# A change to a kernel

A Trainium2 kernel in raw Bass. Each change is traced through the code before it is run; then its result is given, and at the end why.

## The inputs

From the reference program:

~~~python
kernel_name = 'mk_macaron_d1_jaxref_r8_57dfd8'
~~~

The reference program's inputs, by name, type and shape:

~~~text
L0_attn_hidden_states: float32 [4, 1024, 128]
L0_attn_Wq: float32 [128, 128]
L0_attn_bq: float32 [128]
L0_attn_Wk: float32 [128, 128]
L0_attn_bk: float32 [128]
L0_attn_Wv: float32 [128, 128]
L0_attn_bv: float32 [128]
L0_attn_Wo: float32 [128, 128]
L0_attn_bo: float32 [128]
L0_ffn_gate_w: float32 [8, 128]
L0_ffn_w_gate: float32 [8, 512, 128]
L0_ffn_w_up: float32 [8, 512, 128]
L0_ffn_w_down: float32 [8, 128, 512]
~~~

## The kernel

This version passes the check below. Parts that the changes do not touch are left out, as marked.

~~~python
import numpy as np
import concourse.bass as bass
from concourse import mybir
from concourse.alu_op_type import AluOpType as ALU
from contextlib import ExitStack
F32 = mybir.dt.float32
BF16 = mybir.dt.bfloat16
I32 = mybir.dt.int32
ACT = mybir.ActivationFunctionType
AX = mybir.AxisListType
B, N, D = 4, 1024, 128
E, I = 8, 512
CAP = N // E * 2
H, HD = 16, 8
P = 128
CH = N // P
T = B * CH
IC = I // P
SH = CAP // P
HB = 2
HT = HB * CH
ROWS_H = HB * E
EPS = 1e-5
SCALE = float(HD) ** -0.5
G = 4
NQ = B * G
ROUNDS = 10
NF = 11 + ROUNDS
NIT = 4 * E
RUN = 2 * E
# ... lines 31 to 34 left out
def tables():
    place = {}
    for n in range(NF):
        place[divmod(3 + n, 4)] = ("f", 1, n)
    place[8, 0] = ("s", 0)
    for m in range(1, 5):
# ... lines 41 to 53 stand in the diff
    order += [place[at] for at in sorted(place) if at[0] >= RUN]
    side = {key: i for i, key in enumerate(order)}
    behind = {(8, 20): ("p", 0, 0), (8, 23): ("p", 0, 1), (12, 20): ("p", 1, 0), (12, 23): ("p", 1, 1),
              (14, 16): ("f", 2, 0), (14, 19): ("f", 2, 1), (14, 22): ("f", 2, 2), (14, 25): ("f", 2, 3),
              (14, 29): ("f", 2, 4)}
    ring, m = {}, 0
    for q in range(NQ):
# ... lines 61 to 67 left out
    for u, at in ((4, 22), (5, 28), (6, 36), (7, 40)):
        for i in range(4):
            window[divmod(at + i, 32)] = ("PR", u, i)
    win = {window[at]: i for i, at in enumerate(sorted(window))}
    return place, late, side, behind, ring, m, window, win
def program(nc, t, x1, out, zd, qk, vp, md, ud, dd, rd):
    ctx = ExitStack()
    with ctx:
# ... lines 76 to 79 left out
        def sem(name):
            return ctx.enter_context(nc.semaphore(name))
        place, late, side, behind, ring, RINGS, window, win = tables()
        X = sb("X", [P, T, D], F32)
# ... lines 84 to 86 left out
        Z = sb("Z", [P, HT, D], F32)
# ... lines 88 to 96 left out
        earlier = sb("earlier", [P, P], BF16)
# ... lines 98 to 135 left out
        onehot = sb("onehot", [P, HB, CH, CAP], BF16)
        row = sb("row", [P, HB * SH], F32)
        idx = [sb(f"idx{i}", [P, HB * SH], I32) for i in range(6)]
        idxo = [sb(f"idxo{i}", [P, HB * SH], I32) for i in range(6)]
        gain = [sb(f"gain{i}", [P, HB * SH], F32) for i in range(6)]
        xg = [sb(f"xg{i}", [P, HB * SH, D], F32) for i in range(2)]
        wg = [sb(f"wg{i}", [P, I], F32) for i in range(2)]
        wu = [sb(f"wu{i}", [P, I], F32) for i in range(2)]
        wd = [sb(f"wd{i}", [P, IC, D], F32) for i in range(2)]
# ... lines 145 to 147 left out
        wq = sb("wq", [P, 2, D], F32)
        wqT = sb("wqT", [P, 2, D], F32)
        wr = sb("wr", [P, 2, D], F32)
        bq = sb("bq", [P, 2], F32)
        br = sb("br", [P, 2], F32)
        wv = sb("wv", [P, D], F32)
        bvc = sb("bvc", [P, 1], F32)
        bvb = sb("bvb", [P, D], F32)
        wo = sb("wo", [P, D], F32)
        bo = sb("bo", [P, D], F32)
# ... lines 158 to 166 left out
        U = [sb(f"U{i}", [P, N], F32) for i in range(3)]
# ... lines 168 to 177 left out
        ye = Pt[:, 0, 1, :].rearrange("p (k d) -> p k d", d=D)
        ye = [ye[:, 0:4, :], ye[:, 4:8, :]]
        sg = Pt[:, 1, 0, :].rearrange("p (i n) -> p i n", i=2)
        hid = [Pt[:, 2 + i, :, :].rearrange("p a (b n) -> p (a b) n", b=2) for i in range(2)]
        pS = pb("pS", [P, 3, 512])
        pA = [pb(f"pA{i}", [P, 2, 512]) for i in range(2)]
        pO = pb("pO", [P, 512])
        pG = [pS[:, 0, :], pS[:, 1, :]]
# ... lines 186 to 191 stand in the diff
        s_x = [sem(f"x{b}") for b in range(B)]
        s_copy = sem("copy")
        s_fill = sem("fill")
        s_ve = sem("ve")
        s_sd = sem("sd")
        s_shift = sem("shift")
        s_zlo = sem("zlo")
        s_zhi = sem("zhi")
        s_zst = sem("zst")
        s_side = sem("side")
# ... lines 202 to 212 left out
        s_idx = sem("idx")
# ... lines 214 to 216 left out
        s_xt = sem("xt")
        s_gate = sem("gate")
        s_up = sem("up")
        s_silu = sem("silu")
        s_hid = sem("hid")
# ... lines 222 to 227 stand in the diff
        s_win = sem("win")
        s_winr = sem("winr")
        s_v = sem("v")
        s_vs = sem("vs")
        s_vst = sem("vst")
# ... lines 233 to 251 left out
        s_S = sem("S")
        s_exp = sem("exp")
        s_pv = sem("pv")
        s_U = sem("U")
# ... lines 256 to 265 left out
        def bank_of_use(key):
            return pA[ring[key] % 2][:, 0, :] if key in ring else sidebank
        def written(key):
            return (s_A, ring[key] + 1) if key in ring else (s_side, side[key] + 1)
        def was_read(key):
            return (s_Ar, ring[key] + 3) if key in ring else (s_room, side[key] + 1)
# ... lines 272 to 280 left out
        def batches(j):
            h = j // E % 2
            return 2 * h, 2 * h + 1
        def adds_before(j):
            return 256 * (j // RUN) + 32 * (j % E)
# ... lines 286 to 289 left out
        def _(sp):
# ... lines 291 to 294 left out
            def load_weights(j):
                if j >= 2:
                    sp.wait_ge(s_down, j - 1)
# ... lines 298 to 300 left out
                sp.dma_start(wd[p][:, :, :], t["w_down"][e].rearrange("(i p) d -> p i d", p=P)).then_inc(s_w[p], 16)
            def store_z(i):
                sp.wait_ge(s_zlo, i + 1)
                sp.wait_ge(s_zhi, i + 1)
# ... lines 305 to 320 left out
            for h in range(2):
                sp.dma_start(x1[h], t["x"][h * HB * N:(h + 1) * HB * N, :]).then_inc(s_copy, 16)
# ... lines 323 to 335 left out
            def store_values(b):
                if b < 2:
                    sp.wait_ge(*was_read(("s", 10 * b + 14)))
# ... lines 339 to 342 left out
            def load(q):
# ... lines 344 to 355 left out
                for op, dst, blocks in ((0, Qst[k], ((0, 0, 3), (3, 0, 2), (5, 0, 1))),
                                        (1, Kst[k], ((0, 0, 1), (1, 0, 1), (2, 0, 1), (3, 1, 1), (4, 1, 1), (5, 2, 1)))):
                    for r in range(2):
                        rows = qk[op][:, r].rearrange("q k (d j) n -> q (k d) (j n)", j=2)[q]
                        for block, part, n in blocks:
                            sp.dma_start(dst[64 * r + 8 * block:64 * r + 8 * (block + n), :, :].rearrange("p j n -> p (j n)"),
                                         rows[8 * part:8 * (part + n), :]).then_inc(s_ld[k], 16)
# ... lines 363 to 371 left out
            def store(q):
                k = q % 3
                sp.wait_ge(s_U, 2 * q + 3)
# ... lines 375 to 377 left out
            def load_results(b):
                end = min(G * (b + 1), NQ - 1)
                for k in range(3):
                    sp.wait_ge(s_ust[k], 16 + 128 * len(range(k, end, 3)))
                if b >= 2:
                    sp.wait_ge(*written(("p", b - 2, 1)))
                sp.dma_start(num[0:32 * (end - G * b), b % 2, :],
                             ud[b * G:end].rearrange("q h d n -> (q h d) n")).then_inc(s_nd[b % 2], 16)
                if b < B - 1:
                    sp.dma_start(dens[:, :], dd[b * G:end].rearrange("q h (s n) -> (q h s) n", n=P)).then_inc(s_nd[b % 2], 16)
# ... lines 388 to 398 left out
            def last_group(half):
                cols = slice(half * 512, (half + 1) * 512)
                sp.wait_ge(s_U, 2 * NQ + half)
                for a, kind in ((num, 0), (den, 1)):
                    for h in range(4):
                        sp.dma_start(a[96 + 8 * h:104 + 8 * h, 1, cols],
                                     U[(NQ - 1) % 3][32 * h + 8 * kind:32 * h + 8 * kind + 8, cols]).then_inc(s_nd[1 - half], 16)
            def write_out(b):
                sp.wait_ge(*was_read(("p", b, 1)))
# ... lines 408 to 410 left out
            for b in range(2):
                sp.wait_ge(s_scat[b], 256)
# ... lines 413 to 424 left out
            for b in range(2, B):
                sp.wait_ge(s_scat[b], 256)
# ... lines 427 to 438 left out
            for q in range(1, NQ):
# ... lines 440 to 442 left out
                if q + 2 < NQ:
# ... lines 444 to 447 left out
                if q + 1 < NQ:
# ... lines 449 to 465 left out
            for j in range(19, NIT):
                load_weights(j)
        @block.gpsimd
        def _(pool):
# ... lines 470 to 475 left out
            for n, (a, value) in enumerate(rows):
                GP.memset(a, value).then_inc(s_rows, 1)
                pool.wait_ge(s_rows, n + 1)
            def gather(j):
                p = j % 2
                if j % E == 0:
                    pool.wait_ge(s_zst, 32 * (j // E + 1))
                pool.wait_ge(s_idx, j + 1)
                if j >= 2:
                    pool.wait_ge(s_xtr, j - 1)
                pool.sem_inc(s_held, 1)
                for k in range(HB * SH):
                    pool.indirect_dma_start(
                        xg[p][:, k, :], None, zd[j // E % 2], bass.IndirectOffsetOnAxis(idx[j % 6][:, k:k + 1], 0)
                    ).then_inc(s_gath[p], 16)
            def scatter(j):
                acc = x1[j // E] if j < RUN else out
# ... lines 493 to 506 stand in the diff
                    ).then_inc(s_scat[batches(j)[k // SH]], 16)
            def gains(hh):
                v = vals[hh % 2][:, :, :, :].rearrange("p t e k -> p (t e) k")
                flat = lambda a: a[:, :, :].rearrange("p c r -> p (c r)")
                pool.wait_ge(s_const, 16 * 8)
# ... lines 512 to 515 left out
                GP.tensor_tensor(half[:, :, :], affc[:, :, :], halves[:, :, :], ALU.mult).then_inc(s_vals, 1)
# ... lines 517 to 532 left out
            def products(u):
                pool.wait_ge(s_winr, win["PR", u, 1] + 1)
                GP.tensor_tensor(scr[:, u % 2, :], scr[:, u % 2, :], cos[:, :], ALU.mult).then_inc(s_mul, 1)
                pool.wait_ge(s_winr, win["PR", u, 3] + 1)
                GP.tensor_tensor(scr[:, 2 + u % 2, :], scr[:, 2 + u % 2, :], sin[:, :], ALU.mult).then_inc(s_mul, 1)
            def maxima(q):
                pool.wait_ge(s_mx, q + 1)
                pool.wait_ge(s_mt, q + 1)
                GP.tensor_tensor(mparts[:, :, 0, :], mx[:, :, :], onesm[:, :, :], ALU.mult).then_inc(s_pool, 1)
# ... lines 542 to 544 left out
                GP.tensor_tensor(mparts[:, :, 1, :], mres[:, :, :], onesm[:, :, :], ALU.mult).then_inc(s_pool, 1)
                pool.wait_ge(s_pool, 3 * q + 3)
                GP.tensor_tensor(mparts[:, :, 2, :], mres[:, :, :], mparts[:, :, 1, :], ALU.subtract).then_inc(s_mp, 1)
            def add_bias(b):
                pool.wait_ge(s_zhi, B + b + 1)
# ... lines 550 to 552 left out
            def normalise(i):
                pool.wait_ge(s_shift, i + 1)
                pool.wait_ge(*turned(i - 2))
                pool.wait_ge(s_zst, 64)
                for n in range(CH):
                    r = i % B * CH + n
                    last = GP.tensor_scalar(Z[:, i % 2 * CH + n, :], X[:, r, :], mv[:, r, 0:1], rstd[:, r:r + 1],
                                            ALU.subtract, ALU.mult)
                    if n == CH // 2 - 1:
                        last.then_inc(s_zlo, 1)
                last.then_inc(s_zhi, 1)
            pool.wait_ge(s_fill, 2)
            gains(0)
            gather(0)
            gather(1)
            pool.wait_ge(s_aconst, 16 * 10)
            GP.tensor_tensor(bvb[:, :], ones[:, :], bvc[:, 0:1].to_broadcast([P, D]), ALU.mult).then_inc(s_bvb, 1)
            for it in range(RUN):
                if it + 2 < RUN:
                    gather(it + 2)
# ... lines 573 to 576 left out
            scatter(RUN - 1)
# ... lines 578 to 600 left out
            def context(b):
                pool.wait_ge(s_nd[b % 2], 32 * (b // 2 + 1))
                pool.wait_ge(s_den[b % 2], 256 * (b // 2 + 1))
                GP.tensor_tensor(num[:, b % 2, :], num[:, b % 2, :], den[:, b % 2, :], ALU.mult).then_inc(s_ctx, 1)
            for q in range(1, NQ):
# ... lines 606 to 612 left out
                if q == 13:
                    normalise(8)
                    normalise(9)
                if q == 14:
                    gains(2)
# ... lines 618 to 629 stand in the diff
            for b in range(B):
                pool.wait_ge(s_scat[b], 512)
        @block.scalar
        def _(act):
            S = nc.scalar
# ... lines 635 to 652 stand in the diff
                    act.wait_ge(*written(key))
                    S.activation(ZT[:, n * 512:(n + 1) * 512], sidebank, ACT.Copy).then_inc(s_room, 1)
                elif n == 4:
                    act.wait_ge(*was_read(key))
                    S.activation(lexp[:, :, :], lsub[:, :, :], ACT.Exp).then_inc(s_lexp, 1)
                elif n < 7:
                    act.wait_ge(*written(key))
                    S.activation(affT[:, (n - 5) * 512:(n - 4) * 512], sidebank, ACT.Copy).then_inc(s_room, 1)
# ... lines 661 to 677 left out
            def setup(m):
                key = ("s", m)
                if 1 <= m < 5:
                    act.wait_ge(*written(key))
                    S.activation(ZT[:, (m - 1) * 512:m * 512], sidebank, ACT.Copy).then_inc(s_room, 1)
                elif m >= 5 and (m - 5) % 5 == 4:
                    u = (m - 5) // 5
                    act.wait_ge(*written(key))
                    values_out(u, sidebank).then_inc(s_room, 1)
                    high(u)
            def between(it, k):
                key = place.get((it, k))
# ... lines 690 to 693 left out
                if (it, k) == (0, 0):
                    deviation(2)
                    deviation(3)
                if (it, k) == (0, 1):
                    normalise(2)
                if (it, k) == (0, 2):
                    normalise(3)
                if (it, k) == (9, 3):
                    deviation(4)
                    deviation(5)
                if (it, k) == (10, 0):
                    normalise(4)
                if (it, k) == (10, 2):
                    normalise(5)
                if (it, k) == (12, 2):
# ... lines 709 to 720 stand in the diff
                    act.wait_ge(s_up, 4 * (j - 1))
                S.activation(xt[:, j % 2, :], pT, ACT.Copy).then_inc(s_xt, 1)
            def expert(it):
                last = it + 1 in (RUN, NIT)
                for u in range(IC):
                    n = 4 * it + u
                    act.wait_ge(s_gate, n + 1)
                    if n >= 2:
                        act.wait_ge(s_hid, n - 1)
# ... lines 730 to 735 left out
                    if u == 2:
                        if not last:
                            turn_tokens(it + 1)
                        between(it, 3)
                between(it, 4)
            deviation(0)
            normalise(0, 4)
            deviation(1)
            normalise(1, 4)
# ... lines 745 to 748 left out
            turn_tokens(0)
            for it in range(RUN):
# ... lines 751 to 769 left out
            deviation(6)
            deviation(7)
            act.wait_ge(s_sd, 8)
            S.activation(warm[:, :], sd[:, 0:8], ACT.Exp)
            normalise(6)
# ... lines 775 to 806 left out
            act.nop().then_inc(s_U, 1)
            def result(q, half):
                k = q % 3
                act.wait_ge(s_pv, 16 * q + 8 * half + 12)
                act.wait_ge(s_ust[k], 128 * (q // 3) + 16)
                S.activation(U[k][:, half * 512:(half + 1) * 512], pO[:, :], ACT.Copy).then_inc(s_U, 1)
            def group(q):
                k = q % 3
                for s in range(16):
                    for j in range(2):
                        act.wait_ge(s_S, 32 * q + 2 * s + j + 1)
                        act.wait_ge(s_pv, 16 * q + s + 1)
# ... lines 819 to 825 left out
                        if 4 * s + 2 * j + 2 == TURN and q + 1 < NQ:
# ... lines 827 to 837 left out
                    if q == 12 and s == 1:
                        deviation(8)
                        deviation(9)
                        act.wait_ge(s_sd, 10)
                        S.activation(warm[:, :], sd[:, 0:8], ACT.Exp)
                    if q == 13 and s == 11:
# ... lines 844 to 854 stand in the diff
        def _(pe):
            M = nc.tensor
            done = [0]
            def open_bank(key):
                if key in ring:
# ... lines 860 to 866 left out
            def front(hh, n):
                bank, sem = open_bank(("f", hh, n))
                i = 2 * hh + (n // 2 if n < 4 else 0) + (4 if hh >= 2 else 0)
                if n < 4:
                    pe.wait_ge((s_zlo, s_zhi)[n % 2], i + 1)
                    for k in range(4):
                        last = M.transpose(bank[:, k * P:(k + 1) * P], Z[:, 4 * n + k, :], ident[:, :])
                elif n == 4:
                    pe.wait_ge(*was_read(("f", hh, 3)))
                    for k in range(HT):
                        last = M.matmul(bank[:, k * E:(k + 1) * E], ZT[:, k * P:(k + 1) * P], gate_t[:, :], start=True, stop=True)
                elif n < 7:
                    if n == 5:
                        pe.wait_ge(s_aff, hh + 1)
                    for k in range(4):
                        last = M.matmul(bank[:, k * P:(k + 1) * P], aff[:, 4 * (n - 5) + k, :, :].rearrange("p j r -> p (j r)"),
                                        ident[:, :], start=True, stop=True)
                elif n == 7:
                    pe.wait_ge(s_affc, hh + 1)
                    for k in range(4):
                        last = M.matmul(bank[32 * k:32 * k + 32, 0:P], affc[:, 2 * k:2 * k + 2, :].rearrange("p c r -> p (c r)"), ident[:, :],
                                        start=True, stop=True, tile_position=(0, 32 * k))
                elif n < 8 + ROUNDS:
                    pe.wait_ge(s_cnt, (ROUNDS + 2) * hh + n - 7)
                    last = M.matmul(bank[:, 0:1], same_try[:, :], passed[:, :], start=True, stop=True)
                elif n == 8 + ROUNDS:
                    pe.wait_ge(s_cnt, (ROUNDS + 2) * hh + ROUNDS + 1)
                    M.matmul(bank[:, 0:1], same_row[:, :], cgt[:, :], start=True, stop=True)
                    last = M.matmul(bank[:, 1:2], earlier[:, :], ceq[:, :], start=True, stop=True)
                elif n == 9 + ROUNDS:
                    pe.wait_ge(s_cnt, (ROUNDS + 2) * hh + ROUNDS + 2)
                    last = M.matmul(bank[:, 0:1], earlier[:, :], csel[:, :], start=True, stop=True)
                else:
                    pe.wait_ge(s_slotp, hh + 1)
                    last = M.matmul(bank[:, 0:P], slotp[:, :], identb[:, :], start=True, stop=True)
                last.then_inc(sem, 1)
            def project(op, w, a, bank):
                return M.matmul(bank, w[:, op, :], ZT[:, a * 512:(a + 1) * 512], start=True, stop=True)
# ... lines 905 to 910 left out
            def setup(m):
# ... lines 912 to 919 left out
                elif m < 5:
                    pe.wait_ge((s_zhi, s_zlo)[m % 2], 4 + (m - 1) // 2 + 1)
                    for k in range(4):
                        last = M.transpose(bank[:, k * P:(k + 1) * P], Z[:, 4 * (m - 1) + k, :], ident[:, :])
                else:
                    u, i = divmod(m - 5, 5)
                    if i == 0:
                        pe.wait_ge(*was_read(("s", 2 * (u // 2) + 2)))
# ... lines 928 to 932 left out
            def project_out(b, g):
                bank, sem = open_bank(("p", b, g))
                pe.wait_ge(s_ctx, b + 1 if b < 3 else b + 1 + g)
                for k in range(4):
                    last = M.matmul(bank[:, k * D:(k + 1) * D], num[:, b % 2, (4 * g + k) * P:(4 * g + k + 1) * P], wo[:, :],
                                    start=True, stop=True)
                last.then_inc(sem, 1)
            def use(key):
                if key[0] == "f":
                    front(key[1], key[2])
                elif key[0] == "s":
                    setup(key[1])
                else:
                    project_out(key[1], key[2])
            def between(it, k):
                if (it, k) in place:
                    use(place[it, k])
            def compact(j):
                if j:
                    pe.wait_ge(s_idx, j)
                if j % E == 0:
                    pe.wait_ge(s_vals, 6 * (j // E + 1))
                for b in range(HB):
                    pe.wait_ge(s_onehot, 2 * j + b + 1)
                    for s in range(SH):
                        for c in range(CH):
                            last = M.matmul(pI[:, (b * SH + s) * 5:(b * SH + s + 1) * 5],
                                            onehot[:, b, c, s * P:(s + 1) * P], vals[j // E % 2][:, c * HB + b, j % E, :],
                                            start=(c == 0), stop=(c == CH - 1))
                last.then_inc(s_comp, 1)
            def turn_tokens(j):
                pe.wait_ge(s_gath[j % 2], 64 * (j // 2 + 1))
                if j:
                    pe.wait_ge(s_xt, j)
                for k in range(4):
                    last = M.transpose(pT[:, k * P:(k + 1) * P], xg[j % 2][:, k, :], ident[:, :])
                last.then_inc(s_xtr, 1)
            def gate_up(it, u):
                p, n = it % 2, 4 * it + u
                if u == 0:
                    pe.wait_ge(s_xt, it + 1)
                    pe.wait_ge(s_w[p], 48 * (it // 2 + 1))
                if n >= 2:
                    pe.wait_ge(s_hid, n - 1)
                M.matmul(pG[u % 2], wg[p][:, u * P:(u + 1) * P], xt[:, p, :], start=True, stop=True).then_inc(s_gate, 1)
                M.matmul(pU[u % 2], wu[p][:, u * P:(u + 1) * P], xt[:, p, :], start=True, stop=True).then_inc(s_up, 1)
            def down(j, ks):
                p = j % 2
                if ks[0] == 0:
                    pe.wait_ge(s_hid, 4 * j + 4)
                    if j:
                        pe.wait_ge(s_ye, j)
                for k in ks:
                    for i in range(IC):
                        last = M.matmul(pY[:, k * D:(k + 1) * D], hid[p][:, i, k * P:(k + 1) * P], wd[p][:, i, :],
# ... lines 988 to 1004 stand in the diff
                if not last:
                    turn_tokens(it + 1)
# ... lines 1007 to 1016 stand in the diff
            pe.wait_ge(s_const, 16 * 8)
            for n in range(8, NF):
                front(0, n)
            compact(0)
            compact(1)
            turn_tokens(0)
            for it in range(RUN):
                expert(it)
            def piece(q, a):
                k, j, c, half = q % 3, a // 16, (a // 2) % 8, a % 2
                pe.wait_ge(s_Ar, ring[q, a] + 1)
                for r in range(2):
                    last = M.matmul(pA[ring[q, a] % 2][:, r, :], Qst[k][64 * r:64 * r + 48, j, c * P:(c + 1) * P],
                                    Kst[k][64 * r:64 * r + 48, j, half * 512:(half + 1) * 512], start=True, stop=True)
                last.then_inc(s_A, 1)
                if (q, a) in behind:
                    use(behind[q, a])
            def turn_maxima(q, bank):
                pe.wait_ge(s_mp, q)
                return M.transpose(pS[0:96, bank, 0:64].bitcast(BF16), mparts[:, :, :, :].rearrange("p h t c -> p (h t c)"),
                                   identb[:, :])
            def window_use(key):
# ... lines 1039 to 1042 left out
                if key[0] == "T":
                    g = key[1]
                    pe.wait_ge((s_zlo, s_zhi)[g % 2], 7 + g // 2)
                    for k in range(4):
                        last = M.transpose(bank[:, k * P:(k + 1) * P], Z[:, 4 * g + k, :], ident[:, :])
# ... lines 1048 to 1065 left out
            pe.wait_ge(s_hid, 4 * RUN)
            pe.wait_ge(s_idx, RUN)
            pe.wait_ge(s_xt, RUN)
            pe.wait_ge(s_ye, RUN)
            pe.wait_ge(*was_read(("s", 24)))
# ... lines 1071 to 1082 left out
            pe.nop().then_inc(s_pv, 4)
            def values(q, s, a):
                k = q % 3
                if a == 0:
                    pe.wait_ge(s_exp, 64 * q + 4 * s + 6)
                    if s % 8 == 0:
                        pe.wait_ge(s_U, 2 * q + s // 8 + 1)
                cols = slice(256 * a, 256 * a + 256)
                for h in range(4):
                    last = M.matmul(pO[32 * h:32 * h + 16, cols], Vst[k][:, s % 8, h, :],
# ... lines 1093 to 1095 left out
                if a:
                    last.then_inc(s_pv, 1)
            def group(q):
                k = q % 3
                pe.wait_ge(s_mrow[k], 32 * (q // 3) + 32)
                ahead = [(q + 1, a) for a in range(EARLY, 32)] if q + 1 < NQ else []
                if q + 2 < NQ:
                    ahead += [(q + 2, a) for a in range(EARLY)]
                for s in range(16):
# ... lines 1105 to 1107 left out
                    for j in range(2):
                        n = 4 * s + 2 * j
                        pe.wait_ge(s_exp, 64 * q + (n + 2 if n == TURN else n + 1))
                        for r in range(2):
                            last = M.matmul(pS[:, bank_of(k, n + r), :], Kst[k][64 * r:64 * r + ROWS, j, (s % 8) * P:(s % 8 + 1) * P],
                                            Qst[k][64 * r:64 * r + ROWS, j, (s // 8) * 512:(s // 8 + 1) * 512], start=True, stop=True)
                        last.then_inc(s_S, 1)
                        if n + 2 == TURN and q + 1 < NQ:
                            pe.wait_ge(s_exp, 64 * q + TURN)
                            turn_maxima(q + 2, (65 * k + TURN) % 3).then_inc(s_mt, 1)
                        for item in items[j:j + 1]:
                            piece(*item)
                        if s >= 2:
                            values(q, s - 2, j)
                        elif q:
# ... lines 1123 to 1142 stand in the diff
        def _(dve):
            V = nc.vector
            chain = [0]
            def mark(ins):
                chain[0] += 1
# ... lines 1148 to 1151 left out
            def moments(i):
                if i < B:
                    dve.wait_ge(s_x[i], 16)
                elif i < 2 * B:
                    dve.wait_ge(s_x[i % B], 32)
                else:
                    dve.wait_ge(*was_read(("p", i % B, 1)))
                ts = range(i % B * CH, (i % B + 1) * CH)
                for n in ts:
                    last = V.bn_stats(stats[:, n % CH, :], X[:, n, :])
                link(last)
                for n in ts:
                    last = V.bn_aggr(mv[:, n, :], stats[:, n % CH, :])
                link(last)
                V.tensor_scalar(veps[:, tiles(i)], mv[:, tiles(i), 1], EPS, None, ALU.add).then_inc(s_ve, 1)
            def scale_and_shift(i):
                dve.wait_ge(s_sd, i + 1)
                link(V.reciprocal(rstd[:, tiles(i)], sd[:, tiles(i)]))
                V.scalar_tensor_tensor(shift[:, tiles(i)], mv[:, tiles(i), 0], -1.0, rstd[:, tiles(i)], ALU.mult, ALU.mult).then_inc(s_shift, 1)
# ... lines 1171 to 1179 left out
            def front(hh, n):
# ... lines 1181 to 1196 left out
                elif n == 7:
                    V.tensor_copy(affE[:, :], bank[:, 0:P]).then_inc(signal_read(key), 1)
                    dve.wait_ge(s_const, 16 * 8)
                    dve.wait_ge(*was_read(key))
                    compare(0, digits[:, 0:1])
                elif n < 8 + ROUNDS:
                    r = n - 8
                    V.tensor_scalar(step[:, :], bank[:, 0:1], float(1 << (3 * (ROUNDS - 1 - r))), None, ALU.mult).then_inc(signal_read(key), 1)
                    dve.wait_ge(*was_read(key))
# ... lines 1206 to 1208 left out
                    else:
                        link(V.tensor_tensor(thr[:, :], thr[:, :], step[:, :], ALU.bitwise_or))
                        at = thr[:, :].bitcast(F32)
                        V.tensor_scalar(gt[:, :], affE[:, :], at, None, ALU.is_gt, ALU.add, accum_out=cgt[:, :])
                        V.tensor_scalar(eq[:, :], affE[:, :], at, None, ALU.is_equal, ALU.add, accum_out=ceq[:, :]).then_inc(s_cnt, 1)
                elif n == 8 + ROUNDS:
                    V.tensor_scalar(need[:, :], bank[:, 0:1], -1.0, float(CAP), ALU.mult, ALU.add)
                    V.tensor_copy(eqoff[:, :], bank[:, 1:2]).then_inc(signal_read(key), 1)
                    dve.wait_ge(*was_read(key))
                    link(V.tensor_tensor_scan(eqrank[:, :], ones[:, :], eq[:, :], eqoff[:, :], ALU.mult, ALU.add))
                    link(V.scalar_tensor_tensor(seleq[:, :], eqrank[:, :], need[:, :], eq[:, :], ALU.is_le, ALU.mult))
                    V.scalar_tensor_tensor(sel[:, :], gt[:, :], 1.0, seleq[:, :], ALU.mult, ALU.add,
                                           accum_out=csel[:, :]).then_inc(s_cnt, 1)
                elif n == 9 + ROUNDS:
                    V.tensor_copy(seloff[:, :], bank[:, 0:1]).then_inc(signal_read(key), 1)
                    dve.wait_ge(*was_read(key))
                    link(V.tensor_tensor_scan(rank[:, :], ones[:, :], sel[:, :], seloff[:, :], ALU.mult, ALU.add))
                    V.tensor_tensor(slotp[:, :], rank[:, :], sel[:, :], ALU.mult).then_inc(s_slotp, 1)
                else:
                    V.tensor_scalar(slotT[hh % 2][:, :, :].rearrange("p t e -> p (t e)"), bank[:, 0:P], -1.0, None,
                                    ALU.add).then_inc(signal_read(key), 1)
                    dve.wait_ge(*was_read(key))
            def affinities(hh):
# ... lines 1232 to 1235 left out
                for b in range(HB):
                    ts = slice(b * CH, (b + 1) * CH)
                    last = V.tensor_tensor(aff[:, :, :, b * E:(b + 1) * E],
                                           lexp[:, ts, :].unsqueeze(2).to_broadcast([P, CH, 8, E]),
                                           lrec[:, ts].unsqueeze(2).unsqueeze(3).to_broadcast([P, CH, 8, E]), ALU.mult)
                last.then_inc(s_aff, 1)
                for b in range(HB):
                    ts = slice(b * CH, (b + 1) * CH)
                    last = V.tensor_tensor(affc[:, :, b * E:(b + 1) * E], lexp[:, ts, :],
                                           lrec[:, ts].unsqueeze(2).to_broadcast([P, CH, E]), ALU.mult)
                last.then_inc(s_affc, 1)
            def onehots(j, quarter):
                b, e = quarter // 2, j % E
                for c in range(4 * (quarter % 2), 4 * (quarter % 2) + 4):
                    last = V.tensor_scalar(onehot[:, b, c, :], slots[:, :], slotT[j // E % 2][:, c * HB + b, e:e + 1], None,
                                           ALU.is_equal)
                if quarter % 2:
                    last.then_inc(s_onehot, 1)
            def pick(j):
                r = j % 6
                dve.wait_ge(s_comp, j + 1)
                if j >= 6:
                    for b in batches(j - 6):
                        dve.wait_ge(s_scat[b], adds_before(j - 6) + 32)
                picked = pI[:, 0:5 * HB * SH].rearrange("p (k f) -> p k f", f=5)
                V.reduce_sum(gain[r][:, :], picked[:, :, 2:5], AX.X)
                V.reduce_sum(row[:, :], picked[:, :, 0:2], AX.X).then_inc(s_row, 1)
                dve.wait_ge(s_row, j + 1)
                V.tensor_copy(idx[r][:, :], row[:, :]).then_inc(s_idx, 1)
                if j >= NIT - E:
                    V.tensor_scalar(idxo[r][:, :], row[:, :], float(HB * N), None, ALU.add)
            def outputs(j):
                dve.wait_ge(s_down, j + 1)
                if j >= 2:
                    for b in batches(j - 2):
                        dve.wait_ge(s_scat[b], adds_before(j - 2) + 32)
# ... lines 1272 to 1277 stand in the diff
                dve.wait_ge(s_up, n + 1)
                if u == 0 and it >= 2:
                    dve.wait_ge(s_down, it - 1)
                V.tensor_tensor(hid[it % 2][:, u, :], sg[:, u % 2, :], pU[u % 2], ALU.mult).then_inc(s_hid, 1)
            def setup(m):
                key = ("s", m)
                if m == 0:
                    dve.wait_ge(*written(key))
                    V.tensor_copy(wr[:, :, :].rearrange("p o d -> p (o d)"), sidebank[:, 0:2 * D])
                    V.tensor_copy(br[:, :], sidebank[:, 256:258])
                    V.tensor_tensor(bo[:, :], bo[:, :], sidebank[:, 384:512], ALU.add).then_inc(s_room, 1)
                    dve.wait_ge(*was_read(key))
# ... lines 1290 to 1292 left out
                u, i = divmod(m - 5, 5)
# ... lines 1294 to 1301 left out
                V.scalar_tensor_tensor(scr[:, 2 * (i // 2) + u % 2, cols], sidebank, bias[:, op:op + 1], angle[:, cols],
                                       ALU.add, ALU.mult).then_inc(s_room, 1)
                if i == 3:
                    dve.wait_ge(*was_read(key))
# ... lines 1306 to 1323 left out
            def context(b, half):
                cols = slice(half * 512, (half + 1) * 512)
                V.tensor_tensor(num[:, b % 2, cols], num[:, b % 2, cols], den[:, b % 2, cols], ALU.mult).then_inc(s_ctx, 1)
            def use(key):
                if key[0] == "f":
                    front(key[1], key[2])
                elif key[0] == "s":
                    setup(key[1])
                else:
                    add_to_x(key[1], key[2])
            def between(it, k):
                key = place.get((it, k))
                if key:
                    use(key)
                if (it, k) == (0, 1):
                    scale_and_shift(2)
                    scale_and_shift(3)
                if (it, k) == (9, 2):
                    moments(4)
                    moments(5)
                if (it, k) == (9, 4):
                    scale_and_shift(4)
                    scale_and_shift(5)
                if (it, k) == (12, 1):
                    rest(0)
                if (it, k) == (12, 3):
                    lowest(0)
                if (it, k) == (13, 2):
# ... lines 1352 to 1359 stand in the diff
                    if k == 2:
                        dve.wait_ge(s_nd[0], 192)
                    invert(3, 2 * k)
# ... lines 1363 to 1372 stand in the diff
                quarters = it + 3 < end and it + 3 not in (8, 24)
                hidden(it, 0)
                between(it, 0)
                if not first and it + 2 < end and it + 2 not in (8, 24):
                    onehots(it + 2, 3)
                hidden(it, 1)
# ... lines 1379 to 1402 stand in the diff
            def all_onehots(j):
                for quarter in range(4):
                    onehots(j, quarter)
            def first_experts(j):
                for n in (j, j + 1):
                    all_onehots(n)
                    pick(n)
                all_onehots(j + 2)
            moments(0)
            scale_and_shift(0)
            for n in range(4):
                last = V.tensor_scalar(Z[:, n, :], X[:, n, :], mv[:, n, 0:1], rstd[:, n:n + 1], ALU.subtract, ALU.mult)
            last.then_inc(s_zlo, 1)
            moments(1)
            scale_and_shift(1)
            for n in range(CH, CH + 4):
                last = V.tensor_scalar(Z[:, n, :], X[:, n, :], mv[:, n, 0:1], rstd[:, n:n + 1], ALU.subtract, ALU.mult)
            last.then_inc(s_zlo, 1)
            dve.wait_ge(s_fill, 2)
            for n in range(NF):
                front(0, n)
            first_experts(0)
            moments(2)
# ... lines 1426 to 1432 stand in the diff
                V.reduce_max(mx2[:, k, 2 * j:2 * j + 2, c, half], pA[ring[q, a] % 2][:, :, :], AX.X).then_inc(s_Ar, 1)
            def largest(q):
                dve.wait_ge(s_Ar, ring[q, 31] + 3)
                dve.wait_ge(s_mt, q + 1)
                V.tensor_tensor(mx[:, :, :], mx2[:, q % 3, :, :, 0], mx2[:, q % 3, :, :, 1], ALU.max).then_inc(s_mx, 1)
            def among(q, a):
                if (q, a) in behind:
                    use(behind[q, a])
                if (q, a) == (0, 12):
                    moments(6)
                if (q, a) == (0, 13):
                    moments(7)
                if (q, a) == (0, 16):
                    scale_and_shift(6)
                    scale_and_shift(7)
                at = {(0, 30): 4, (1, 3): 5, (1, 13): 6, (1, 18): 7}.get((q, a))
                if at:
                    dve.wait_ge(s_mul, 2 * (at - 3))
                    add_products(at)
# ... lines 1452 to 1458 left out
                if (q, a) == (9, 2):
                    moments(8)
                if (q, a) == (13, 2):
                    moments(9)
                if (q, a) == (13, 20):
                    scale_and_shift(8)
                    scale_and_shift(9)
                if (q, a) == (15, 6):
                    affinities(2)
            dve.nop().then_inc(s_Ar, 2)
            for q in range(NQ):
                for a in range(32):
                    piece(q, a)
# ... lines 1472 to 1484 stand in the diff
    row, eighth = p % ROWS_H, p // ROWS_H
    same = row[:, None] == row[None, :]
    token = np.zeros((P, CH, HB, E, 5), np.float32)
    token[..., 0] = p[:, None, None, None]
    token[..., 1] = (np.arange(CH) * P)[None, :, None, None] + (np.arange(HB) * N)[None, None, :, None]
# ... lines 1490 to 1497 left out
    first = p[p // 2 % 2 == 0]
    turn[first + 2, first] = -1.0
    turn[first, first + 2] = 1.0
# ... lines 1501 to 1515 left out
def kernel(**inputs):
# ... lines 1517 to 1519 left out
    arrays = {
        "x": inputs["L0_attn_hidden_states"].reshape(B * N, D),
# ... lines 1522 to 1529 left out
        "bv": inputs["L0_attn_bv"].reshape(D, 1),
# ... lines 1531 to 1545 left out
~~~

## The check

Each version is built for the chip and then run in the instruction-level simulator with its race detector on. The run must end, and the outputs must be finite and agree with the reference within bounds. A version can fail by a data race, a semaphore race, a deadlock, NaN or inf, wrong values, a read of memory that it has not written, or a refusal by the build. The simulator fills memory that was never written with NaN and refuses most reads of bytes that still belong to an earlier tile.

## Change 1, to the kernel above

~~~diff
--- before.py
+++ after.py
@@ -41,13 +41,14 @@
         place[10, m] = ("s", m)
     for m in range(5, 25):
         place[divmod(39 + m, 4)] = ("s", m)
-    place[16, 2], place[16, 3] = ("f", 3, 0), ("f", 3, 1)
-    place[17, 0], place[17, 1] = ("p", 3, 0), ("p", 3, 1)
-    for n in range(2, NF):
-        place[divmod(70 + n, 4)] = ("f", 3, n)
+    place[16, 4], place[17, 0] = ("p", 3, 0), ("p", 3, 1)
+    for n in range(NF):
+        place[divmod(89 + n, 5)] = ("f", 3, n)
     late = {}
-    for i, key in enumerate([("p", 2, 0), ("p", 2, 1)] + [("f", 2, n) for n in range(5, NF)]):
-        late[32 * (NQ - 2) + 20 + 2 * i] = key
+    for n, at in zip(range(5, NF), (20, 21, 23) + tuple(range(26, 47, 2)) + (49, 52)):
+        late[32 * (NQ - 2) + at] = ("f", 2, n)
+    late[32 * (NQ - 2) + 54] = ("p", 2, 0)
+    late[32 * (NQ - 2) + 63] = ("p", 2, 1)
     order = [("f", 0, n) for n in range(NF)]
     order += [place[at] for at in sorted(place) if at[0] < RUN]
     order += [late[at] for at in sorted(late)]
@@ -186,6 +187,7 @@
         pU = [pS[:, 2, :], pO[:, :]]
         pI, pT = pA[0][:, 0, :], pA[0][:, 1, :]
         sidebank, pY = pA[1][:, 0, :], pA[1][:, 1, :]
+        last_bank = [pY, pT, pI, sidebank]
         s_early = sem("early")
         s_const = sem("const")
         s_aconst = sem("aconst")
@@ -222,6 +224,8 @@
         s_down = sem("down")
         s_held = sem("held")
         s_ye = sem("ye")
+        s_part = sem("part")
+        s_scaled = sem("scaled")
         s_scat = [sem(f"scat{b}") for b in range(B)]
         s_bvb = sem("bvb")
         s_wr = sem("wr")
@@ -493,14 +497,19 @@
                 rows = idxo if j >= NIT - E else idx
                 if j == 0:
                     pool.wait_ge(s_copy, 32)
-                pool.wait_ge(s_ye, j + 1)
+                if j % RUN < RUN - 1:
+                    pool.wait_ge(s_ye, j + 1)
                 for b in batches(j):
                     if j >= RUN and j % E == 0:
                         pool.wait_ge(s_out[b], 16)
                     if adds_before(j):
                         pool.wait_ge(s_scat[b], adds_before(j))
-                pool.sem_inc(s_held, 1)
+                if j % RUN < RUN - 1:
+                    pool.sem_inc(s_held, 1)
                 for k in range(HB * SH):
+                    if j % RUN == RUN - 1:
+                        pool.wait_ge(*((s_scaled, 3 * (j // RUN) + k + 1) if k < 3 else (s_ye, j + 1)))
+                        pool.sem_inc(s_held, 1)
                     pool.indirect_dma_start(
                         acc, bass.IndirectOffsetOnAxis(rows[j % 6][:, k:k + 1], 0),
                         ye[j % 2][:, k, :], None, compute_op=ALU.add
@@ -618,12 +627,10 @@
             gather(RUN)
             gather(RUN + 1)
             for it in range(RUN, NIT):
-                if it + 2 < NIT and it != 22:
+                if it + 2 < NIT:
                     gather(it + 2)
                 if it > RUN:
                     scatter(it - 1)
-                if it == 22:
-                    gather(it + 2)
                 if it == 19:
                     gains(3)
             scatter(NIT - 1)
@@ -635,18 +642,19 @@
             def deviation(i):
                 act.wait_ge(s_ve, i + 1)
                 S.activation(sd[:, tiles(i)], veps[:, tiles(i)], ACT.Sqrt).then_inc(s_sd, 1)
-            def normalise(i, first=0):
+            def normalise(i, first=0, end=CH):
                 act.wait_ge(s_shift, i + 1)
-                if i >= 2:
+                if i >= 2 and not first:
                     act.wait_ge(*turned(i - 2))
                     if i in (2, 3, 4, 5, 10, 11):
                         act.wait_ge(s_zst, 32 * min(i // 2, 3))
-                for n in range(first, CH):
+                for n in range(first, end):
                     r = i % B * CH + n
                     last = S.activation(Z[:, i % 2 * CH + n, :], X[:, r, :], ACT.Identity, bias=shift[:, r:r + 1], scale=rstd[:, r:r + 1])
                     if n == CH // 2 - 1:
                         last.then_inc(s_zlo, 1)
-                last.then_inc(s_zhi, 1)
+                if end == CH:
+                    last.then_inc(s_zhi, 1)
             def front(hh, n):
                 key = ("f", hh, n)
                 if n < 4:
@@ -709,12 +717,17 @@
                     middle(0)
                 if (it, k) == (13, 3):
                     middle(1)
-                if (it, k) == (16, 1):
-                    normalise(10)
-                if (it, k) == (17, 2):
+                if (it, k) == (17, 1):
+                    deviation(10)
                     deviation(11)
                 if (it, k) == (17, 3):
-                    normalise(11)
+                    normalise(10, 0, 4)
+                if (it, k) == (17, 4):
+                    normalise(10, 4)
+                if (it, k) == (18, 0):
+                    normalise(11, 0, 4)
+                if (it, k) == (18, 1):
+                    normalise(11, 4)
             def turn_tokens(j):
                 act.wait_ge(s_xtr, j + 1)
                 if j >= 2:
@@ -844,11 +857,11 @@
                         front(2, 4)
             for q in range(NQ):
                 group(q)
+            act.wait_ge(s_pv, 16 * NQ + 1)
+            turn_tokens(RUN)
             result(NQ - 1, 1)
-            deviation(10)
-            act.wait_ge(s_sd, 11)
+            act.wait_ge(s_sd, 10)
             S.activation(warm[:, :], sd[:, 0:8], ACT.Silu)
-            turn_tokens(RUN)
             for it in range(RUN, NIT):
                 expert(it)
         @block.tensor
@@ -988,17 +1001,32 @@
                                         start=(i == 0), stop=(i == IC - 1))
                 if ks[-1] == 3:
                     last.then_inc(s_down, 1)
+            def last_down(j):
+                p = j % 2
+                pe.wait_ge(s_ye, j)
+                pe.wait_ge(s_xt, j + 1)
+                pe.wait_ge(s_idx, j + 1)
+                pe.wait_ge(*was_read(("s", 24) if j < RUN else ("f", 3, NF - 1)))
+                for i in range(IC):
+                    pe.wait_ge(s_hid, 4 * j + i + 1)
+                    for k in range(4):
+                        last = M.matmul(last_bank[k][:, 0:D], hid[p][:, i, k * P:(k + 1) * P], wd[p][:, i, :],
+                                        start=(i == 0), stop=(i == IC - 1))
+                        if i == IC - 1:
+                            last.then_inc(s_part if k < 3 else s_down, 1)
             def expert(it):
                 first, last = it in (0, RUN), it + 1 in (RUN, NIT)
                 gate_up(it, 0)
                 between(it, 0)
+                if it == RUN:
+                    pe.wait_ge(s_U, 2 * NQ + 1)
                 gate_up(it, 1)
                 if not first:
                     down(it - 1, (0, 1))
                 between(it, 1)
                 if not first:
                     down(it - 1, (2, 3))
-                if it % RUN < RUN - 2 and it != 22:
+                if it % RUN < RUN - 2:
                     compact(it + 2)
                 between(it, 2)
                 gate_up(it, 2)
@@ -1007,10 +1035,8 @@
                 between(it, 3)
                 gate_up(it, 3)
                 between(it, 4)
-                if it == 22:
-                    compact(it + 2)
                 if last:
-                    down(it, (0, 1, 2, 3))
+                    last_down(it)
             pe.wait_ge(s_early, 16 * 2)
             for n in range(8):
                 front(0, n)
@@ -1123,20 +1149,21 @@
                             values(q - 1, 14 + s, j)
                         at = 32 * q + 2 * s + j
                         if at in late:
-                            if late[at] == ("p", 2, 0):
+                            if late[at] == ("f", 2, 5):
                                 pe.wait_ge(s_Ar, RINGS + 2)
                             use(late[at])
-                        if at == 32 * NQ - 4:
+                        if at == 32 * (NQ - 2) + 57:
                             compact(RUN)
+                        if at == 32 * (NQ - 2) + 61:
+                            compact(RUN + 1)
             for q in range(NQ):
                 group(q)
             for s in (14, 15):
                 for a in range(2):
                     values(NQ - 1, s, a)
-            compact(RUN + 1)
-            turn_tokens(RUN)
+                if s == 14:
+                    turn_tokens(RUN)
             pe.wait_ge(s_exp, 64 * NQ + 2)
-            pe.wait_ge(s_U, 2 * NQ + 1)
             for it in range(RUN, NIT):
                 expert(it)
         @block.vector
@@ -1272,6 +1299,13 @@
                 for k in range(HB * SH):
                     last = V.tensor_scalar(ye[j % 2][:, k, :], pY[:, k * D:(k + 1) * D], gain[j % 6][:, k:k + 1], None, ALU.mult)
                 last.then_inc(s_ye, 1)
+            def last_outputs(j):
+                for b in batches(j - 2):
+                    dve.wait_ge(s_scat[b], adds_before(j - 2) + 32)
+                for k in range(HB * SH):
+                    dve.wait_ge(*((s_part, 3 * (j // RUN) + k + 1) if k < 3 else (s_down, j + 1)))
+                    V.tensor_scalar(ye[j % 2][:, k, :], last_bank[k][:, 0:D], gain[j % 6][:, k:k + 1], None,
+                                    ALU.mult).then_inc(s_scaled if k < 3 else s_ye, 1)
             def hidden(it, u):
                 n = 4 * it + u
                 dve.wait_ge(s_silu, n + 1)
@@ -1352,8 +1386,6 @@
                     rest(1)
                 if (it, k) == (14, 0):
                     lowest(1)
-                if (it, k) == (16, 0):
-                    scale_and_shift(10)
                 if it == 16 and k < 4:
                     if k == 0:
                         dve.wait_ge(s_nd[1], 32 + 208 + 128)
@@ -1363,10 +1395,13 @@
                     link(invert(3, 2 * k + 1))
                     if k % 2:
                         context(3, k // 2)
-                if (it, k) == (17, 1):
+                if (it, k) == (17, 0):
                     moments(11)
                 if (it, k) == (17, 2):
+                    scale_and_shift(10)
                     scale_and_shift(11)
+                if (it, k) == (21, 4):
+                    all_onehots(24)
             def expert(it):
                 end = RUN if it < RUN else NIT
                 first = it in (0, RUN)
@@ -1379,24 +1414,18 @@
                 between(it, 1)
                 if not first:
                     outputs(it - 1)
-                if it + 2 < end and it != 22:
+                if it + 2 < end:
                     pick(it + 2)
                     if quarters:
                         onehots(it + 3, 0)
                 between(it, 2)
-                if it == 22:
-                    all_onehots(24)
                 hidden(it, 2)
-                if quarters and it != 22:
+                if quarters:
                     onehots(it + 3, 1)
                 between(it, 3)
                 if it == 5:
                     all_onehots(8)
                 hidden(it, 3)
-                if it == 22:
-                    pick(24)
-                    onehots(25, 0)
-                    onehots(25, 1)
                 if quarters:
                     onehots(it + 3, 2)
                 between(it, 4)
@@ -1426,7 +1455,7 @@
             moments(3)
             for it in range(RUN):
                 expert(it)
-            outputs(RUN - 1)
+            last_outputs(RUN - 1)
             def piece(q, a):
                 k, j, c, half = q % 3, a // 16, (a // 2) % 8, a % 2
                 dve.wait_ge(s_A, ring[q, a] + 1)
@@ -1472,13 +1501,19 @@
                     among(q, a)
                 largest(q)
             for at in sorted(late):
-                use(late[at])
-                if late[at] == ("p", 2, 1):
-                    moments(10)
-            first_experts(RUN)
+                if late[at][0] == "f":
+                    use(late[at])
+            all_onehots(RUN)
+            pick(RUN)
+            use(("p", 2, 0))
+            all_onehots(RUN + 1)
+            pick(RUN + 1)
+            use(("p", 2, 1))
+            moments(10)
+            all_onehots(RUN + 2)
             for it in range(RUN, NIT):
                 expert(it)
-            outputs(NIT - 1)
+            last_outputs(NIT - 1)
 def constants():
     bf = mybir.dt.np(BF16)
     p = np.arange(P)
~~~

### Trace

1. Hunks, in order.
 - `tables`: ("p",3,*) go to (16,4),(17,0); ("f",3,n) to `divmod(89+n,5)`; `late` gets new offsets.
 - New `last_bank` [pY,pT,pI,sidebank] and semaphores `s_part`, `s_scaled`.
 - `scatter`: for j=15,31 it waits per k.
 - Pool: gather(24) loses its deferral.
 - ACT: `normalise` gains an end; new places for deviation/normalise 10 and 11; turn_tokens(16) precedes result(15,1).
 - PE: `last_down`, a moved s_U wait, compact(24) back in line, compact(16)/(17) in the last group, turn_tokens(16) between the last values.
 - DVE: `last_outputs`, moved moments, scale_and_shift and onehots.

2. Tables. NF=21. Keys f,2,5..20 are 16. Offsets number 3 + 11 (26..46) + 2 = 16, so zip drops none. Largest offset 63 gives at=448+63=511, which is q=15, s=15, j=1: reachable. f,3,0 is at (17,4), f,3,1..5 at (18,0..4), f,3,20 at 109=(21,4). Slot k=4 is called by PE and DVE `between(it, 4)` and by ACT `between(it, 4)`. `side` is rebuilt from the sorted places, so it follows PE order.

3. last_down(15) banks. pY: `pe.wait_ge(s_ye, j)`, outputs(14) read it. pT: s_xt>=16, so the xt copy of turn_tokens(15) is done. pI: s_idx>=16; pick(15) reduces both gain and row before the idx copy, on DVE in order. Sidebank: ("s",24) sits at (15,3), the last before RUN, and was_read is awaited. For j=31 the last user is f,3,20. Four interleaved groups each own a bank, so start on i==0 clears no other group's bits, which is what the Trainium skill's PSUM page asks.

4. Counts. s_part becomes 1,2,3 at i=3 for k=0..2, and k=3 raises s_down to 16. The second round gives 4,5,6 and s_down 32. DVE waits `3 * (j // RUN) + k + 1`: 1..3, then 4..6. s_scaled likewise. s_ye rises only at k=3: 16 and 32. DVE reads bank k while PE writes k+1: different banks. After the first half, PE waits `s_ye, RUN` before reusing the banks, and DVE's k=3 follows k=0..2 in queue order.

5. scatter(15): s_scat>=224 (32*7) for batches 2,3, then s_scaled 1,2,3 and s_ye 16. j=31: 256+224=480, s_scaled 4..6, s_ye 32. idxo is written on DVE before last_outputs, so s_scaled covers it. ye[1] reuse waits for scatter j-2. s_held now rises four times for those two; no printed line waits on it.

6. Late section on PE. First late key is ("f",2,5), and `pe.wait_ge(s_Ar, RINGS + 2)` was moved to that key, so sidebank and pI are free of ring tiles. The f,2,5 and f,2,6 reads are DVE's, in its loop over `late`. PE order: f,2,20 at 52, p,2,0 at 54, compact(16) at 57, compact(17) at 61, p,2,1 at 63. DVE order: f's, all_onehots(16), pick(16), p,2,0, all_onehots(17), pick(17), p,2,1. compact(16) needs s_onehot 34: available after f,2,20. pick(16) needs 57; compact(17) needs s_idx 17 and onehots(17), which follow p,2,0 (54). No cycle. The onehot rewrite for 17 follows pick(16)'s s_comp 17 wait.

7. turn_tokens(16). PE needs gather(16), which needs s_idx 17: at 57 at latest. pT is idle. ACT copies into xt after `act.wait_ge(s_pv, 16 * NQ + 1)` = 257. s_pv starts at 4, so 257 = 4+240+13: values(15,12) is complete. Does xt share Pt? Its line is left out; ye and sg are views of Pt, and exp of s waits 16q+s+1, meaning a four-slot rotation. Slot 0 was last used by s=12, so 257 is the exact count for slot 0. sg and hid need slots 1..3: gate_up(16,0) follows all values on PE, and MATMULs complete in order.

8. pO. pU[1] is pO. gate_up(16,0) uses pS banks 0 and 2, after s_exp 64*NQ+2. Before gate_up(16,1), `pe.wait_ge(s_U, 2 * NQ + 1)`=33 = 1+32, so result(15,1) has read pO. ACT issues that result before expert(16), with s_pv 260 coming from values(15,15), which does not wait on ACT's copy. No cycle.

9. normalise 10/11. moments(11) at DVE (17,0), after p,3,1 in that slot; ACT (17,1) needs s_ve 12; DVE (17,2) needs s_sd 11,12; ACT (17,3) needs s_shift 11. DVE reaches (17,2) after outputs(16) and hidden(17,1), neither needing a later ACT slot. f,3,0 at (17,4) waits zlo 11 from (17,3); f,3,1 at (18,0) waits zhi 11 from (17,4); f,3,2 waits zlo 12 from (18,0); f,3,3 at (18,2) waits zhi 12 from (18,1). ACT's key use comes before the normalise of that slot, so each front has its data one slot earlier. Skipping `turned` when first is nonzero is covered by the first half's wait on ACT's queue.

10. p,3: context(3,0) and (3,1) run at k=1,3 of it=16, s_ctx 4 and 5; PE uses them at (16,4) and (17,0). Ordered.

11. Expert 24. all_onehots(24) runs at (21,4) after f,3,20 wrote slotT[1] and after pick(23) saw s_comp 24. s_onehot goes 48→50. compact(24) at it=22 needs s_idx 24 and s_vals 24; gains(3) is issued on Pool at it=19, after affc is due around (18,3). pick(24), then `quarters` for it=22 (25 is allowed) gives onehots(25,0..2), and it=23 gives quarter 3. gather(24) precedes scatter(21) on Pool and needs pick(24), which needs outputs(21), which needs only scatter(19). No cycle.

12. SP is the open place. Lines 449 to 465 hold store_z(10), store_z(11), write_out and load_weights(18) in an order that is not shown. If load_weights(18) stood behind store_z(11), expert(18) would wait for weights while zlo 12 waits on (18,0). Likewise a write_out(2) ahead of a still-needed load would be exposed by p,2,1 moving to 511. The printed lines show no such order.

13. Weighing. Every printed wait and count agrees. The riskiest new access is the xt write into a probability slot, closed by the 257 wait; the shared last banks are closed by the four waits in last_down. The remaining danger is a hang through the unseen SP order. The forecast is a pass.

Verdict before the run: it passes the check (chance of passing: 77 in 100).

### Result

The version passed the check.

## Why change 1 passed

A near version failed with a data race:

~~~text
PsumBankConflict: PSUM bank conflict (core 0): Activation READ(pA1) and the earlier PE WRITE(pA1) both use PSUM bank 5, partitions 0-31, and nothing orders them: the earlier instruction is PE instruction #1120 and engine Activation is only synchronized with PE instructions through #1110.
Prior Instruction I-6736 :  PE Matmult out=[dt.float32@pA1_set:[[1024, 128], [1, 128]]] in=[dt.float32@wd1_set+128:[[512, 128], [1, 128]], dt.float32@Pt_set+7040:[[8192, 128], [1, 128]]] start_tensor_calc=False stop_tensor_calc=False tile_size=(128, 128) tile_position=(0, 0) 
[cut]
~~~

From that version to this one:

~~~diff
--- before.py
+++ after.py
@@ -1005,4 +1005,7 @@
                 p = j % 2
                 pe.wait_ge(s_ye, j)
+                pe.wait_ge(s_xt, j + 1)
+                pe.wait_ge(s_idx, j + 1)
+                pe.wait_ge(*was_read(("s", 24) if j < RUN else ("f", 3, NF - 1)))
                 for i in range(IC):
                     pe.wait_ge(s_hid, 4 * j + i + 1)
~~~

The place most easily broken is the new `last_down`. It spreads the last expert's product over four banks, `last_bank = [pY, pT, pI, sidebank]`, and starts at i=0 after `s_hid` reaches 4*j+1, while the old `down` waited for 4*j+4 and wrote only pY.

The near version lacked the `s_xt`, `s_idx` and `was_read` waits. Its message names a PE write to pA1 without an offset, which is `sidebank`. Input `Pt_set+7040` is hid[1], whose base is 6144, plus 512 plus 384, so i=1, k=3; `wd1_set+128` agrees on i=1. The ACT read is likely that of ("s",24), placed at (15,3): `values_out(u, sidebank)`. For j=31 the bank's last reader is DVE, so j=15 fits.

ACT does that read before its u=3 activation, so only the `s_hid` wait of i=3 would follow it; i=0 to 2 would not. `pe.wait_ge(*was_read(("s", 24) if j < RUN else ("f", 3, NF - 1)))` holds PE until the read is done. The other two added waits guard pT and pI; no run shows either missing alone (not run).

The rule comes from the message and the Trainium skill's PSUM page: two engines on one bank and quadrant need an order. The simulator's pass does not settle the chip.

The trace in hindsight. Step 3 decided it: it matched each of the four banks to a wait, the near version's missing one among them. Step 13 ranked the xt write as riskiest, but also named these four waits.

Step 11 has a false "only": "outputs(21), which needs only scatter(19)". `outputs` also has `dve.wait_ge(s_down, j + 1)`, which is 22 there; no cycle follows from it. The other recounted numbers hold, 257 = 4+240+13 and 33 = 1+32 among them.

Step 7's placing of xt in a probability slot, step 11's timing of affc and step 12's SP order rest on left-out lines. The pass settles that none of them fails in the simulator.

To carry over. When a final product is spread over PSUM banks that other work used and starts before its last input is ready, check for each bank that a wait on its last reader stands before the first matmul, since a wait on a later input comes too late.
